# A change to a kernel

A Trainium2 kernel in raw Bass. Each change is traced through the code before it is run; then its result is given, and at the end why.

## The inputs

From the reference program:

~~~python
kernel_name = 'mk_gnn_preln_d2_gnn_r8_0da2e2'
~~~

The reference program's inputs, by name, type and shape:

~~~text
x: float32 [12500, 32]
src: int32 [200000]
dst: int32 [200000]
edge_attr_3: float32 [200000, 3]
L0_gnn_stn1_w: float32 [125, 1, 64]
L0_gnn_stn1_b: float32 [64]
L0_gnn_stn2_w: float32 [125, 64, 64]
L0_gnn_stn2_b: float32 [64]
L0_gnn_stn3_w: float32 [64, 64]
L0_gnn_stn3_b: float32 [64]
L0_gnn_stn4_w: float32 [64, 3]
L0_gnn_stn4_b: float32 [3]
L0_gnn_conv_w: float32 [125, 32, 32]
L0_gnn_conv_b: float32 [32]
L1_gnn_W_gat: float32 [32, 128]
L1_gnn_attn_l: float32 [4, 32]
L1_gnn_attn_r: float32 [4, 32]
L1_gnn_W_ih: float32 [96, 128]
L1_gnn_W_hh: float32 [96, 32]
L1_gnn_b_ih: float32 [96]
L1_gnn_b_hh: float32 [96]
~~~

## The kernel

This version passes the check below. Parts that the changes do not touch are left out, as marked.

~~~python
from contextlib import ExitStack
import concourse.bass as bass
from concourse import mybir
F32 = mybir.dt.float32
BF16 = mybir.dt.bfloat16
I32 = mybir.dt.int32
U32 = mybir.dt.uint32
ALU = mybir.AluOpType
ACT = mybir.ActivationFunctionType
X = mybir.AxisListType.X
P = 128
N = 12500
E = 200000
NB = -(-N // P)
NP = NB * P
NT = 1568
EP = P * NT
LAST = E - (P - 1) * NT
G = 8
# ... lines 20 to 26 left out
FEAT = 32
HID = 64
# ... lines 29 to 36 left out
TAIL = BROWS
# ... lines 38 to 48 left out
RING = 4
SET = 7
# ... lines 51 to 105 left out
def layer_norm_relu(dve, chain, act_turn, act_done, turn, out, x, tmp, stat):
# ... lines 107 to 115 left out
    dve.wait_ge(act_done, turn)
# ... lines 117 to 183 left out
def count_and_prefix(nc, c, d, sem):
# ... lines 185 to 189 left out
    with nc.Block() as block, ExitStack() as ctx:
# ... lines 191 to 197 left out
        follow, corner = sb("cnt_follow", [P, P]), sb("cnt_corner", [P, P])
# ... lines 199 to 215 left out
        def _(dve):
# ... lines 217 to 237 left out
            with dve.Fori(0, NG // 2) as i:
                for u in range(2):
                    dve.wait_ge(free, i * 2 + u + 1)
                    at = bass.ds((i * 2 + u) * G, G)
                    dve.tensor_tensor(lo_hot[:, u, :, :], bc(c.ramp_bf[:, :].unsqueeze(1), [P, G, P]),
                                      bc(c.src_lo[:, at].unsqueeze(2), [P, G, P]), ALU.is_equal).then_inc(made, 1)
                    dve.tensor_tensor(hi_hot[:, u, :, :], bc(c.ramp_bf[:, 0:NB].unsqueeze(1), [P, G, NB]),
                                      bc(c.src_hi[:, at].unsqueeze(2), [P, G, NB]), ALU.is_equal).then_inc(made, 1)
# ... lines 246 to 249 left out
            for k in range(0, NB, SET):
                at = slice(k, k + SET)
# ... lines 252 to 327 left out
        def _(pe):
# ... lines 329 to 335 left out
            def sums(k, cnt):
                pe.matmul(total[:, k * P:k * P + NB], c.ones[:, :], cnt, start=True, stop=True)
                pe.matmul(within[:, k * P:k * P + NB], c.after[:, :], cnt, start=True, stop=True).then_inc(counted, 1)
# ... lines 339 to 354 left out
            pe.transpose(turned[0:1, 2 * P:3 * P], most[:, :], c.ident[:, :]).then_inc(counted, 1)
# ... lines 356 to 363 left out
def sort_edges(nc, c, d, sem):
# ... lines 365 to 380 left out
    with nc.Block() as block, ExitStack() as ctx:
# ... lines 382 to 386 left out
        earlier = sb("rk_earlier", [P, 2, P])
        in_tile, before = sb("rk_in_tile", [P, 2, G]), sb("rk_before", [P, 2, G])
# ... lines 389 to 394 left out
        rows = ps("rk_rows_ps", [P, 2, G, P])
# ... lines 396 to 398 left out
        def _(dve):
            def hots(g, u):
                at = bass.ds(g * G, G)
                dve.tensor_tensor(lo_hot[:, u, :, :], bc(c.ramp_bf[:, :].unsqueeze(1), [P, G, P]),
                                  bc(c.src_lo[:, at].unsqueeze(2), [P, G, P]), ALU.is_equal).then_inc(hots_made, 1)
                dve.tensor_tensor(hi_hot[:, u, :, :], bc(c.ramp_bf[:, 0:NB].unsqueeze(1), [P, G, NB]),
                                  bc(c.src_hi[:, at].unsqueeze(2), [P, G, NB]), ALU.is_equal).then_inc(hots_made, 1)
            dve.memset(tail[:, :, :], -1.0).then_inc(tail_made, 1)
            dve.memset(blank[:, :, :], 0.0).then_inc(blank_made, 1)
            dve.memset(earlier[:, 0, :], 1.0).then_inc(earlier_made, 1)
            dve.tensor_copy(earlier[:, 1, :], c.before[:, :]).then_inc(earlier_made, 1)
# ... lines 410 to 413 left out
            with dve.Fori(0, NG // 2) as i:
                for u in range(2):
# ... lines 416 to 420 left out
                    for j in range(G):
# ... lines 422 to 427 left out
                        dve.tensor_tensor_reduce(junk_l[:, u, j, :], look[:, j % 2, 0:NB], hi_hot[:, u, j, :], 1.0, 0.0,
                                                 ALU.mult, ALU.add, before[:, u, j:j + 1]).then_inc(sums, 1)
# ... lines 430 to 445 left out
        def _(pe):
            def turn(g, u):
                pe.wait_ge(hots_made, g * 2 + 2)
                if not (isinstance(g, int) and g == 0):
                    pe.wait_ge(lo_ready, g * 4)
                for j in range(G):
                    last = pe.transpose(lo_ps[:, j, :], lo_hot[:, u, j, :], c.ident_bf[:, :])
                last.then_inc(turned, 1)
# ... lines 454 to 461 left out
            pe.matmul(run[:, 0:NB], c.ident[:, :], c.base[:, 0, :], start=True, stop=True).then_inc(updated, 1)
# ... lines 463 to 483 left out
        def _(act):
            def take_cols(g, u):
                act.activation(cols[:, u, :], c.src[:, bass.ds(g * G, G)], ACT.Copy).then_inc(cols_made, 1)
            def take_lo(u, q):
                act.activation(lo_t[:, u, 2 * q:2 * q + 2, :], lo_ps[:, 2 * q:2 * q + 2, :], ACT.Copy)\
# ... lines 489 to 491 left out
            act.activation(table[:, 0, :], run[:, 0:NB], ACT.Copy).then_inc(table_ready, 1)
# ... lines 493 to 495 left out
            with act.Fori(0, NG // 2) as i:
                for u in range(2):
# ... lines 498 to 501 left out
                    act.activation(rec[:, u, :, :], c.rec[:, bass.ds(g * G, G), :], ACT.Copy).then_inc(rec_ready, 1)
                    for k in range(G // 2):
                        act.wait_ge(updated, g * (G // 2) + k + 2)
                        act.activation(table[:, (k + 1) % 2, :], run[:, 0:NB], ACT.Copy).then_inc(table_ready, 1)
# ... lines 506 to 511 left out
        def _(pool):
            pool.wait_ge(tail_made, 1)
            for u in range(2):
                at = EP + u * (TAIL // 2)
                pool.dma_start(d.rec[at:at + TAIL // 2, :].rearrange("(p t) w -> p (t w)", p=P), tail[:, u, :])\
                    .then_inc(scattered[u], 16)
            with pool.Fori(0, NG // 2) as i:
# ... lines 519 to 529 left out
def block_loop(eng, passes, body, before=None, end=None):
    n = eng.value_load(passes, min_val=1, max_val=EP // BROWS + 1)
    with eng.Fori(0, n) as o:
        if before is not None:
            before(o)
        with eng.Fori(0, NB // 2) as h:
            for u in range(2):
                body(h * 2 + u, o * (NB // 2) + h, u)
        if end is not None:
            end(o)
class Offsets:
# ... lines 541 to 550 left out
    def step(self, dve, o):
# ... lines 552 to 556 left out
def hat_sides(act, c, pos, hat, sides, bend, bent, count, ready):
    for j, knot, scale in ((0, 0, -4.0), (4, 1, 4.0)):
        act.activation(hat[:, :, :, j], pos, ACT.Relu, bias=c.knots[:, knot:knot + 1], scale=scale)
    for k, knot, scale in ((0, 2, -4.0), (1, 3, 4.0)):
        act.activation(sides[:, :, :, k], pos, ACT.Relu, bias=c.knots[:, knot:knot + 1], scale=scale)
    act.activation(bend, pos, ACT.Abs, bias=c.knots[:, 3:4], scale=4.0).then_inc(bent, 1)
    act.wait_ge(bent, count)
    act.activation(hat[:, :, :, 2], bend, ACT.Relu, bias=c.knots[:, 0:1], scale=-1.0).then_inc(ready, 1)
def conv_of_ones(nc, c, d, sem, conv_out):
# ... lines 566 to 573 left out
    added = sem("c1_added")
# ... lines 575 to 582 left out
    with nc.Block() as block, ExitStack() as ctx:
# ... lines 584 to 593 left out
        wsb = sb("c1_w", [K, HID])
# ... lines 595 to 598 left out
        def _(sp):
# ... lines 600 to 603 left out
            def body(b, pair, u):
                sp.wait_ge(summed, pair * 2 + u + 1)
                sp.wait_ge(copied, (pair * 2 + u) * 2 + 2)
                off = sp.value_load(offsets.now[0:1, bass.ds(b, 1)], min_val=0, max_val=EP)
                sp.dma_start(rin[:, u, :, :], d.rec[bass.ds(off, BROWS), :].rearrange("(p t) w -> p t w", t=BT))\
                    .then_inc(loaded[u], 16)
            block_loop(sp, c.block_passes[:, 0:1], body, before=next_pass)
        @block.vector
        def _(dve):
            dve.memset(conv_out, 0.0).then_inc(cleared, 1)
# ... lines 614 to 616 left out
            dve.sem_inc(added, 2)
            def body(b, pair, u):
                item = pair * 2 + u
                def after_step(n):
                    dve.wait_ge(seq, item * steps + n)
                def make_mark(t):
                    w = slice(t, t + half)
                    dve.tensor_tensor(mark[:, u, w, :], bc(rel[:, w].unsqueeze(2), [P, half, P]),
                                      bc(c.ramp[:, :].unsqueeze(1), [P, half, P]), ALU.is_equal).then_inc(mark_made, 1)
                def make_basis(t):
                    w = slice(t, t + half)
                    dve.tensor_tensor(basis[:, u, w, :, :],
                                      bc(plane[:, u, w, :, :].rearrange("p t a b -> p t (a b)").unsqueeze(3),
                                         [P, half, 25, 5]),
                                      bc(hat[:, u, w, 2, :].unsqueeze(2), [P, half, 25, 5]), ALU.mult)\
                        .then_inc(basis_made, 1)
                dve.wait_ge(summed, item + 1)
                dve.wait_ge(loaded[u], pair * 16 + 16)
                dve.tensor_scalar(rel[:, :], rin[:, u, :, 0], c.first[:, bass.ds(b, 1)], None, ALU.subtract)\
                    .then_inc(seq, 1)
                after_step(1)
                make_mark(0)
                dve.wait_ge(sides_made, item + 1)
                for k in range(2):
                    dve.scalar_tensor_tensor(hat[:, u, :, :, 1 + 2 * k], hat[:, u, :, :, 4 * k], -2.0, sides[:, u, :, :, k],
                                             ALU.mult, ALU.add).then_inc(hats_made, 1)
                dve.wait_ge(hats_made, item * 2 + 2)
                dve.tensor_tensor(plane[:, u, :, :, :], bc(hat[:, u, :, 0, :].unsqueeze(3), [P, BT, 5, 5]),
                                  bc(hat[:, u, :, 1, :].unsqueeze(2), [P, BT, 5, 5]), ALU.mult).then_inc(seq, 1)
                make_mark(half)
                after_step(2)
                make_basis(0)
                make_basis(half)
                dve.wait_ge(mark_made, item * 2 + 2)
                dve.sem_inc(seq, 1)
            def next_pass(o):
                dve.wait_ge(kept, o * (NB * 16) + (NB * 16 + 32))
                offsets.step(dve, o)
            block_loop(dve, c.block_passes[:, 0:1], body, end=next_pass)
        @block.tensor
        def _(pe):
            pe.wait_ge(weight_loaded, 16)
            pe.matmul(back[0][0:1, 0:1], c.zeros[:, 0:1], c.zeros[:, 0:1], start=True, stop=True).then_inc(summed, 2)
            def mix(b, item, u):
                pe.wait_ge(added, item + 1)
                pe.matmul(back[u][:, 0:HID], c.ident[:, :],
                          conv_out[:, bass.ds(b, 1), :].rearrange("p b o -> p (b o)"), start=True, stop=False)
                pe.wait_ge(sums_taken, item + 3)
                pe.matmul(back[u][:, 0:HID], sums[:, u, :], wsb[:, :], start=False, stop=True).then_inc(mixed, 1)
            def body(b, pair, u):
                item = pair * 2 + u
                pe.wait_ge(sums_taken, item + 1)
                for t in range(BT):
                    if t % half == 0:
                        pe.wait_ge(mark_made, item * 2 + t // half + 1)
                        pe.wait_ge(basis_made, item * 2 + t // half + 1)
                    last = pe.matmul(acc[u][:, 0:P], basis[:, u, t, :, :].rearrange("p a b -> p (a b)"), mark[:, u, t, :],
                                     start=(t == 0), stop=(t == BT - 1))
                last.then_inc(summed, 1)
                if u == 1:
                    mix(b - 1, item - 1, 0)
                    mix(b, item, 1)
            block_loop(pe, c.block_passes[:, 0:1], body)
        @block.scalar
        def _(act):
# ... lines 682 to 687 left out
            def take(b, item, u):
                act.wait_ge(mixed, item + 1)
                act.activation(conv_out[:, bass.ds(b, 1), :].rearrange("p b o -> p (b o)"), back[u][:, 0:HID], ACT.Copy)\
                    .then_inc(added, 1)
            def prepare(b, pair, u):
# ... lines 693 to 695 left out
                act.activation(keep[:, u, :, 0:1], rin[:, u, :, 0:1], ACT.Copy).then_inc(copied, 1)
                act.activation(keep[:, u, :, 1:4], rin[:, u, :, 2:5], ACT.Copy).then_inc(copied, 1)
                hat_sides(act, c, rin[:, u, :, 2:5], hat[:, u, :, :, :], sides[:, u, :, :, :], bend[:, u, :, :], bent,
                          item + 1, sides_made)
            def store(b, pair, u):
# ... lines 701 to 705 left out
                off = act.value_load(offsets.now[0:1, bass.ds(b, 1)], min_val=0, max_val=EP)
                act.dma_start(d.rows[bass.ds(off, BROWS), HID:HID + KEEP].rearrange("(p t) w -> p t w", t=BT),
                              keep[:, u, :, :]).then_inc(kept, 16)
            def take_sums(item, u):
                act.wait_ge(summed, item + 3)
                act.activation(sums[:, u, :], acc[u][:, 0:P], ACT.Copy).then_inc(sums_taken, 1)
            n = act.value_load(c.block_passes[:, 0:1], min_val=1, max_val=EP // BROWS + 1)
            with act.Fori(0, n) as o:
# ... lines 714 to 716 left out
                with act.Fori(0, NB // 2 - 1) as h:
# ... lines 718 to 731 left out
def flow_conv(nc, c, d, sem, name, turn, table, width, feats, outs, weight, conv_out, moved):
    first_word = HID - width
    words = width + (KEEP if moved is None else 4)
    src_word = width
    gathered = c.gathered[turn]
    stored = c.stored[turn]
# ... lines 738 to 750 left out
    added = sem(f"{name}_added")
    weight_loaded = sem(f"{name}_weight")
    need_ready = sem(f"{name}_need_ready")
    cleared = sem(f"{name}_cleared")
    pieces = GW2 // 2
    slot = SLOT_OF[turn]
    tiles = RING * slot
    turns, slots = NT // tiles, NT // slot
    loads = 16 * (GW2 if moved is None else GW2 + 1)
# ... lines 760 to 765 stand in the diff
        b_pe_turn, b_act_turn = sem("mt_pe_turn"), sem("mt_act_turn")
        b_mixed, b_low, b_opened, b_deep, b_moved, b_rowed, b_stored, b_clear = (
            sem(f"mt_{x}") for x in ("mixed", "low", "opened", "deep", "moved", "rowed", "stored", "clear"))
    with nc.Block() as block, ExitStack() as ctx:
        sb, ps, _ = allocators(nc, ctx)
        ring = sb(f"{name}_ring", [P, RING, slot, width])
        at = sb(f"{name}_at", [P, 2, RING, slot], U32)
# ... lines 773 to 788 left out
        if moved is None:
            bias2 = sb("mt_bias2", [P, HID])
            w3, b3, b3_neg = sb("mt_w3", [HID, HID]), sb("mt_b3", [HID, 1]), sb("mt_b3_neg", [HID, 1])
            w4, b4 = sb("mt_w4", [HID, 3]), sb("mt_b4", [1, 3])
            v1, under1, over1, fall1, hid2 = (sb(f"mt_{n}", [P, HID]) for n in ("v1", "under1", "over1", "fall1", "hid2"))
            hid2_t, under2, over2, fall2, hid3 = (sb(f"mt_{n}", [HID, P]) for n in ("hid2_t", "under2", "over2", "fall2",
                                                                                 "hid3"))
            row, step = sb("mt_row", [P, 36]), sb("mt_step", [P, 4])
            turn_ps, deep_ps = ps("mt_turn_ps", [P, 512]), ps("mt_deep_ps", [P, 512])
        if moved is not None:
# ... lines 799 to 804 left out
        def _(pool):
            rows_v = d.rows[0:EP, first_word:HID].rearrange("(t p) w -> p t w", p=P)
            def take_places(t, h):
                pool.tensor_copy(at[:, h, :, :].rearrange("p u g -> p (u g)"), c.dst_at[:, bass.ds(t * tiles, tiles)])\
                    .then_inc(at_made, 1)
            def gather_slot(h, u):
                for j in range(slot):
                    pool.indirect_dma_start(
                        out=ring[:, u, j, :], out_offset=None, in_=table,
                        in_offset=bass.IndirectOffsetOnAxis(ap=at[:, h, u, j:j + 1], axis=0)).then_inc(gathered[u], 16)
            def store_slot(t, u):
                pool.wait_ge(gathered[u], t * (16 * slot) + 16 * slot)
                pool.sem_inc(pool_turn, 1)
                pool.dma_start(rows_v[:, bass.ds(t * tiles + u * slot, slot), :], ring[:, u, :, :]).then_inc(stored[u], 16)
# ... lines 819 to 834 left out
            with pool.Fori(0, (turns - 1) // 2 - (1 if turns % 2 else 0)) as i:
# ... lines 836 to 844 left out
        def _(sp):
            offsets.load(sp)
            if moved is None:
                sp.dma_start(bias2[:, :], broadcast_row(d.stn2_b, HID)).then_inc(b_loaded, 16)
                sp.dma_start(w3[:, :], d.stn3_w).then_inc(b_loaded, 16)
                sp.dma_start(b3[:, :], d.stn3_b.rearrange("(o a) -> o a", a=1)).then_inc(b_loaded, 16)
                sp.dma_start(w4[:, :], d.stn4_w).then_inc(b_loaded, 16)
                sp.dma_start(b4[:, :], d.stn4_b.rearrange("(a o) -> a o", a=1)).then_inc(b_loaded, 16)
            sp.dma_start(wsb[:, :, :], weight).then_inc(weight_loaded, 16)
            def load_windows(o, b):
                landed = sp.value_load(need[0:1, bass.ds(b, 1)], min_val=1, max_val=slots)
                sp.wait_ge(done, landed)
                sp.sem_inc(sp_turn, 1)
                for q in range(2):
                    sp.wait_ge(spread_made, (o * NB + b) * (2 * pieces) + (q + 1) * pieces)
                    for half in range(2):
                        _, offs = nc.values_load_multi_w_load_instructions(
                            offsets.now[0:1, bass.ds(b * NW + (q * 2 + half) * G, G)], engines=(sp.engine,),
                            min_val=0, max_val=EP,
                            skip_runtime_bounds_check_because="prefix sums of EP counts, kept under EP by a pass's step")
                        for w in range(G):
                            sp.dma_start(rin[:, q, half * G + w, :],
                                         d.rows[bass.ds(offs[w], P), first_word:first_word + words])\
                                .then_inc(loaded[q], 16)
                    if moved is not None:
                        sp.dma_start(trow[:, q, :, :].rearrange("p n k -> p (n k)"),
                                     bc(moved[bass.ds(b * P + q * GW2 * WN, GW2 * WN), :]
# ... lines 872 to 874 left out
            with sp.Fori(0, n) as o:
# ... lines 876 to 878 left out
                sp.wait_ge(spread_made, o * (NB * 2 * pieces) + 2 * pieces)
                sp.sem_inc(sp_turn, 1)
                with sp.Fori(0, NB) as b:
                    load_windows(o, b)
        @block.vector
        def _(dve):
            dve.memset(conv_out, 0.0).then_inc(cleared, 1)
            dve.tensor_copy(need[:, :], c.need[:, turn, :]).then_inc(need_ready, 1)
            dve.wait_ge(cleared, 1)
            dve.sem_inc(added, 1)
            dve.sem_inc(spread_made, 2 * pieces)
            if moved is None:
                dve.memset(row[:, :], 0.0).then_inc(b_clear, 1)
# ... lines 892 to 914 stand in the diff
                    dve.wait_ge(seq, m * steps + n)
                def make_spread(*ks):
                    for k in ks:
                        w = slice(k * 2, k * 2 + 2)
                        dve.tensor_tensor(spread[:, q, w, :, :], bc(mark[:, q, w, :].unsqueeze(2), [P, 2, feats, WN]),
# ... lines 920 to 927 stand in the diff
                                      ALU.is_equal).then_inc(seq, 1)
                def make_plane(h):
                    dve.tensor_tensor(plane[:, q, :, :, :], bc(h[:, :, 0, :].unsqueeze(3), [P, GW2, 5, 5]),
                                      bc(h[:, :, 1, :].unsqueeze(2), [P, GW2, 5, 5]), ALU.mult).then_inc(seq, 1)
                def make_basis(h):
                    for w in (slice(0, G), slice(G, GW2)):
                        dve.tensor_tensor(basis[:, q, w, :, :],
                                          bc(plane[:, q, w, :, :].rearrange("p g a b -> p g (a b)").unsqueeze(3),
                                             [P, G, 25, 5]),
                                          bc(h[:, w, 2, :].unsqueeze(2), [P, G, 25, 5]), ALU.mult)\
                            .then_inc(basis_made, 1)
                        if w.start == 0:
# ... lines 940 to 945 stand in the diff
                    h = rin[:, q, :, src_word + 4:src_word + 19].rearrange("p w (k j) -> p w k j", j=5)
                    make_plane(h)
                    after_step(1)
                    make_mark()
                    after_step(2)
                    make_basis(h)
                    after_step(3)
                    make_spread(*range(pieces))
# ... lines 954 to 960 left out
                dve.tensor_tensor(tsel[:, :, :, :].rearrange("p g r k -> p (g r) k"),
                                  bc(mark[:, q, :, :].rearrange("p g r -> p (g r)").unsqueeze(2), [P, GW2 * WN, 3]),
                                  trow[:, q, :, 0:3], ALU.mult).then_inc(seq, 1)
# ... lines 964 to 976 left out
                dve.scalar_tensor_tensor(hat[:, q, :, :, 1::2].rearrange("p g k j -> p (g k) j"),
                                         hat[:, q, :, :, 0::4].rearrange("p g k j -> p (g k) j"), -2.0,
                                         sides[:, q, :, :, :].rearrange("p g k j -> p (g k) j"),
                                         ALU.mult, ALU.add).then_inc(seq, 1)
                make_spread(6)
                after_step(8)
                make_plane(hat[:, q, :, :, :])
                make_spread(7)
                after_step(9)
# ... lines 986 to 998 stand in the diff
        @block.tensor
# ... lines 1000 to 1024 stand in the diff
                pe.sem_inc(b_moved, 1)
            def body(b, item, q):
                m = item * 2 + q
                for w in range(GW2):
                    pp = q * pieces + w // 2
                    if w % G == 0:
                        pe.wait_ge(basis_made, m * 2 + w // G + 1)
                    if w % 2 == 0:
                        pe.wait_ge(spread_made, (m + 2) * pieces + w // 2 + 1)
                        pe.wait_ge(taken, item * (2 * pieces) + pp + 1)
                    last = pe.matmul(acc[pp % BANKS][:, (w % 2) * WN * feats:(w % 2 + 1) * WN * feats],
                                     basis[:, q, w, :, :].rearrange("p a b -> p (a b)"),
# ... lines 1037 to 1044 stand in the diff
                for i in range(each):
                    for k in range(strips):
                        f = k * each + i
                        last = pe.matmul(mix[k * outs:(k + 1) * outs, 0:P], wsb[:, f, :], sums[:, f, :],
                                         start=(i == 0), stop=(i == each - 1))
                last.then_inc(mixed, 1)
                pe.wait_ge(added, item + 1)
                pe.matmul(back[:, 0:outs], c.ident[:, :],
                          conv_out[:, bass.ds(b, 1), :].rearrange("p b o -> p (b o)"), start=True, stop=False)
                pe.wait_ge(mixed_taken, item + 1)
                pe.matmul(back[:, 0:outs], mix_sb[0:strips * outs, :], stack, start=False, stop=True)\
# ... lines 1056 to 1104 stand in the diff
                act.sem_inc(b_copied, 1)
                act.sem_inc(b_opened, 1)
                act.sem_inc(b_rowed, 1)
                act.sem_inc(b_stored, 32)
            n = act.value_load(c.passes[0], min_val=1, max_val=EP // P)
            with act.Fori(0, n) as o:
                def take_sums(b, q):
                    item = o * NB + b
                    for pp in range(q * pieces, (q + 1) * pieces):
                        act.wait_ge(summed, item * (2 * pieces) + 2 * pieces + pp + 1)
                        act.activation(
# ... lines 1116 to 1123 stand in the diff
                    act.activation(mix_sb[0:strips * outs, :], mix[0:strips * outs, 0:P], ACT.Copy)\
                        .then_inc(mixed_taken, 1)
                    act.wait_ge(turned, item + 1)
                    act.activation(conv_out[:, bass.ds(b, 1), :].rearrange("p b o -> p (b o)"), back[:, 0:outs],
                                   ACT.Copy).then_inc(added, 1)
                def make_sides(b, q):
                    if moved is not None:
                        m = (o * NB + b) * 2 + q
                        act.wait_ge(placed, m + 1)
                        hat_sides(act, c, pos[:, q, :, :], hat[:, q, :, :, :], sides[:, q, :, :, :], bend[:, :, :], bent,
                                  m + 1, sides_made)
                def block_of(b):
                    make_sides(b, 1)
                    take_sums(b, 0)
                    if not (isinstance(b, int) and b == NB - 1):
# ... lines 1139 to 1153 stand in the diff
def broadcast_row(row, n):
    return bc(row.rearrange("(a n) -> a n", a=1), [P, n])
def elu(dve, chain, act_turn, act_done, turn, v, low):
    chain(dve.tensor_scalar(low, v, 0.0, None, ALU.min))
    dve.sem_inc(act_turn, 1)
    dve.wait_ge(act_done, turn)
    chain(dve.scalar_tensor_tensor(v, v, 0.0, low, ALU.max, ALU.add))
    chain(dve.tensor_scalar(v, v, -1.0, None, ALU.add))
def conv_to_hidden(nc, c, d, sem, name, hid, bias_dram, table):
    loaded, chain_sem = sem(f"{name}_loaded"), sem(f"{name}_chain")
    low_ready, exp_ready, stored, made = (sem(f"{name}_{x}") for x in ("low", "exp", "stored", "made"))
    with nc.Block() as block, ExitStack() as ctx:
        sb, _, _ = allocators(nc, ctx)
        low = sb(f"{name}_low_sb", [P, NB, HID])
        bias = sb(f"{name}_bias", [P, HID])
        @block.sync
        def _(sp):
            sp.dma_start(bias[:, :], broadcast_row(bias_dram, HID)).then_inc(loaded, 16)
            if table is not None:
                sp.wait_ge(made, 1)
                sp.dma_start(node_view(table, HID), hid).then_inc(stored, 16)
                sp.wait_ge(stored, 16)
        @block.scalar
        def _(act):
            act.wait_ge(low_ready, 1)
            act.activation(low[:, :, :], low[:, :, :], ACT.Exp).then_inc(exp_ready, 1)
        @block.vector
        def _(dve):
            chain = Chain(dve, chain_sem)
            chain(dve.tensor_scalar(c.rdeg[:, :], c.deg[:, :], 1.0, None, ALU.max))
            chain(dve.reciprocal(c.rdeg[:, :], c.rdeg[:, :]))
            chain(dve.tensor_tensor(hid, hid, bc(c.rdeg[:, :].unsqueeze(2), [P, NB, HID]), ALU.mult))
            dve.wait_ge(loaded, 16)
            chain(dve.tensor_tensor(hid, hid, bc(bias[:, :].unsqueeze(1), [P, NB, HID]), ALU.add))
            elu(dve, chain, low_ready, exp_ready, 1, hid, low[:, :, :])
            dve.sem_inc(made, 1)
def second_norm(nc, c, d, sem):
# ... lines 1191 to 1195 left out
    with nc.Block() as block, ExitStack() as ctx:
        sb, ps, _ = allocators(nc, ctx)
        bias = sb("n2_bias", [P, FEAT])
# ... lines 1199 to 1207 left out
        def _(sp):
            sp.dma_start(bias[:, :], broadcast_row(d.conv_b, FEAT)).then_inc(loaded, 16)
# ... lines 1210 to 1217 left out
        def _(act):
            act.wait_ge(var_ready, 1)
            act.activation(stat[:, 2, :], stat[:, 1, :], ACT.Sqrt).then_inc(std_ready, 1)
            for s in range(NB // SET):
# ... lines 1222 to 1224 left out
                act.activation(h_t[:, :], turned_ps[:, 0:cols], ACT.Copy).then_inc(copied, 1)
        @block.tensor
        def _(pe):
            pe.wait_ge(normed, 1)
            for s in range(NB // SET):
                if s:
                    pe.wait_ge(copied, s)
                for j in range(SET):
                    last = pe.transpose(turned_ps[:, j * P:(j + 1) * P], c.h[:, s * SET + j, :], c.ident[:, :])
# ... lines 1234 to 1242 left out
        def _(dve):
            chain = Chain(dve, chain_sem)
            dve.wait_ge(loaded, 64)
            chain(dve.tensor_tensor(c.sum3[:, :, :], c.sum3[:, :, :], bc(c.rdeg[:, :].unsqueeze(2), [P, NB, FEAT]),
                                    ALU.mult))
            chain(dve.tensor_tensor(c.sum3[:, :, :], c.sum3[:, :, :], bc(bias[:, :].unsqueeze(1), [P, NB, FEAT]),
# ... lines 1249 to 1251 left out
            for k in range(2):
                chain(dve.tensor_tensor(prod[:, k, :], wg[:, :], attn[:, k, :], ALU.mult))
# ... lines 1254 to 1264 left out
def attention_flow(nc, c, d, sem, out):
# ... lines 1266 to 1270 left out
    prod_made, summed, added = (sem(f"at_{x}") for x in ("prod_made", "summed", "added"))
# ... lines 1272 to 1282 left out
    with nc.Block() as block, ExitStack() as ctx:
# ... lines 1284 to 1300 left out
        bias = sb("gr_bias", [FEAT + 1, 2, H3])
        wg, wg_t, both = sb("gr_wg", [P, P]), sb("gr_wg_t", [P, P]), sb("gr_both", [P, P])
# ... lines 1303 to 1311 left out
        def _(sp):
            key_v = d.src_key[0:EP, :].rearrange("(s p j) w -> s p (j w)", p=P, j=AT_SLOT)
            rows_v = d.rows4[0:EP, :].rearrange("(s p j) w -> s p (j w)", p=P, j=AT_SLOT)
            def load_places(s, u):
                sp.dma_start(place[:, u, :].bitcast(F32), key_v[bass.ds(s, 1), :, :].rearrange("s p j -> (s p) j"))\
# ... lines 1317 to 1322 left out
            sp.dma_start(bias[FEAT:FEAT + 1, 0, :], d.b_ih.rearrange("(a f) -> a f", a=1)).then_inc(loaded, 16)
            sp.dma_start(bias[FEAT:FEAT + 1, 1, :], d.b_hh.rearrange("(a f) -> a f", a=1)).then_inc(loaded, 16)
            sp.wait_ge(wg_cleared, 1)
            for h in range(HEADS):
                at = slice(h * FEAT, (h + 1) * FEAT)
                sp.dma_start(wg[at, at], d.W_gat[:, at]).then_inc(wg_loaded, 16)
            n = sp.value_load(c.run_passes[0:1, 0:1], min_val=1, max_val=EP // RUN + 1)
            with sp.Fori(0, n) as o:
                sp.wait_ge(pass_begun, o + 1)
                sp.sem_inc(sp_turn, 1)
                with sp.Fori(0, AT_TURNS - 1) as t:
                    for u in range(AT_RING):
                        sp.wait_ge(gathered[u], t * (16 * AT_SLOT) + 16 * AT_SLOT)
                        sp.sem_inc(sp_turn, 1)
                        sp.dma_start(rows_v[bass.ds(t * AT_RING + u, 1), :, :].rearrange("s p w -> (s p) w"),
# ... lines 1338 to 1355 left out
        def _(pool):
# ... lines 1357 to 1380 left out
            with pool.Fori(0, n) as o:
# ... lines 1382 to 1385 left out
                with pool.Fori(0, lead) as t:
                    gather_turn(o, t)
                with pool.Fori(0, rest) as i:
                    gather_turn(o, i + lead)
                    load_runs(o, i, i + cover)
                with pool.Fori(rest, NB // 2) as i:
# ... lines 1392 to 1406 left out
        def _(dve):
# ... lines 1408 to 1428 left out
            chain(dve.tensor_tensor(whh_t[FEAT:FEAT + 1, 0:2 * FEAT], bias[FEAT:FEAT + 1, 0, 0:2 * FEAT],
                                    bias[FEAT:FEAT + 1, 1, 0:2 * FEAT], ALU.add))
            chain(dve.tensor_copy(whh_t[FEAT:FEAT + 1, 2 * FEAT:H3], bias[FEAT:FEAT + 1, 0, 2 * FEAT:H3]))
# ... lines 1432 to 1437 left out
            def scale(i, item):
                pair = bass.ds(i * 2, 2)
                dve.wait_ge(added, item * 2 + (NB + 2))
                dve.wait_ge(turned, item + 1)
                dve.tensor_copy(hs[:, :, :], c.h[:, pair, :]).then_inc(gate_seq, 1)
                dve.tensor_scalar(rden[:, :, :], c.acc[:, pair, P:P + HEADS], 1e-30, None, ALU.max).then_inc(gate_seq, 1)
                dve.wait_ge(gate_seq, item * gate_steps + 2)
                dve.reciprocal(rden[:, :, :], rden[:, :, :]).then_inc(gate_seq, 1)
                dve.wait_ge(gate_seq, item * gate_steps + 3)
                for v in range(2):
                    last = dve.tensor_tensor(xs[:, v, :, :],
                                             c.acc[:, bass.ds(i * 2 + v, 1), 0:P].rearrange("p b (h f) -> p (b h) f", h=HEADS),
                                             bc(rden[:, v, :].unsqueeze(2), [P, HEADS, FEAT]), ALU.mult)
                    if v == 0:
                        last.then_inc(gate_seq, 1)
                last.then_inc(scaled, 1)
            def gate(i, item):
# ... lines 1455 to 1457 left out
                dve.tensor_tensor(gap[:, :, :], g_ps[:, :, H3:P], rz[:, :, 0:FEAT], ALU.mult).then_inc(gate_seq, 1)
# ... lines 1459 to 1463 left out
                dve.tensor_tensor(gap[:, :, :], gap[:, :, :], rz[:, :, FEAT:2 * FEAT], ALU.mult).then_inc(gate_seq, 1)
# ... lines 1465 to 1474 left out
            def body(b, item, v):
# ... lines 1476 to 1487 left out
                dve.scalar_tensor_tensor(s, s, SLOPE, s, ALU.mult, ALU.max).then_inc(seq, 1)
# ... lines 1489 to 1502 left out
                dve.wait_ge(added, item + 1)
                den = c.acc[:, bass.ds(b, 1), P:P + HEADS].rearrange("p b h -> p (b h)")
                dve.tensor_tensor(den, den, weight[:, v, RUN, :], ALU.mult).then_inc(seq, 1)
# ... lines 1506 to 1520 left out
                dve.wait_ge(added, item + (NB - 1))
# ... lines 1522 to 1524 left out
            with dve.Fori(0, n) as o:
                dve.wait_ge(pass_begun, o + 1)
                dve.sem_inc(dve_turn, 1)
                def attend(i):
                    for v in range(2):
                        dve.wait_ge(run_loaded[v], i * 16 + 16)
                    dve.tensor_copy(run_at[:, :], runs[:, bass.ds(i * 2 + 2, 2)]).then_inc(run_at_made, 1)
# ... lines 1532 to 1549 left out
        def _(act):
            act.sem_inc(added, NB)
            def weigh(item, v):
                act.wait_ge(exp_ready, item * 2 + 2)
                act.activation(weight[:, v, :, :], weight[:, v, :, :], ACT.Exp).then_inc(exp_done, 1)
            def take(b, item, v):
                act.wait_ge(summed, item + 3)
                act.activation(c.acc[:, bass.ds(b, 1), 0:P].rearrange("p b f -> p (b f)"), sums[:, v, :], ACT.Copy)\
                    .then_inc(added, 1)
            def lift(item):
                act.wait_ge(turned, item + 2)
                act.activation(x_t[:, :, :].rearrange("p v n -> p (v n)"), x_ps[:, 0:2 * P], ACT.Copy)
                act.activation(h_t[0:FEAT, :, :].rearrange("p v n -> p (v n)"), h_ps[:, 0:2 * P], ACT.Copy).then_inc(copied, 1)
            def open_gates(item):
# ... lines 1564 to 1568 left out
                act.activation(decay[:, :, :], low[:, :, :], ACT.Exp).then_inc(decayed, 1)
# ... lines 1570 to 1585 left out
        def _(pe):
# ... lines 1587 to 1591 left out
            pe.transpose(w_ps[0:FEAT, P:P + H3], whh[:, :], c.ident[0:H3, 0:H3]).then_inc(w_turned, 1)
# ... lines 1593 to 1629 left out
    d.hid_table, d.feat_table, d.move = dram("hid_table", [NP, HID]), dram("feat_table", [NP, 36]), dram("move", [NP, 4])
    d.rows = dram("rows", [EP + TAIL, RWORDS])
# ... lines 1632 to 1650 left out
        c.ident, c.before, c.after = sb("ident", [P, P]), sb("before", [P, P]), sb("after", [P, P])
        c.stack2, c.stack4 = sb("stack2", [P, P // 2]), sb("stack4", [P, P // 4])
        c.ones, c.zeros = sb("ones", [P, P]), sb("zeros", [P, P], BF16)
        c.x, c.h = sb("x_sb", [P, NB, FEAT]), sb("h", [P, NB, FEAT])
        c.deg, c.rdeg = sb("deg", [P, NB]), sb("rdeg", [P, NB])
# ... lines 1656 to 1702 left out
~~~

## The check

Each version is built for the chip and then run in the instruction-level simulator with its race detector on. The run must end, and the outputs must be finite and agree with the reference within bounds. A version can fail by a data race, a semaphore race, a deadlock, NaN or inf, wrong values, a read of memory that it has not written, or a refusal by the build. The simulator fills memory that was never written with NaN and refuses most reads of bytes that still belong to an earlier tile.

## Change 1, to the kernel above

~~~diff
--- before.py
+++ after.py
@@ -760,6 +760,10 @@
     steps = 4 if moved is None else 9
     placed, bent, sides_made = sem(f"{name}_placed"), sem(f"{name}_bent"), sem(f"{name}_sides_made")
     pair = 2 * WN * feats
+    head = 3 if moved is None else 1
+    def earlier(f, b, item, n):
+        if moved is None and not (isinstance(b, int) and b < n):
+            f(b - n, item - n)
     if moved is None:
         b_loaded, b_neg, b_scaled, b_bent, b_lifted, b_hidden, b_turned, b_copied = (
             sem(f"mt_{x}") for x in ("loaded", "neg", "scaled", "bent", "lifted", "hidden", "turned", "copied"))
@@ -892,23 +896,20 @@
                 dve.memset(step[:, :], 0.0).then_inc(b_clear, 1)
                 dve.wait_ge(b_loaded, 16 * 5)
                 dve.tensor_scalar(b3_neg[:, :], b3[:, :], -1.0, None, ALU.mult).then_inc(b_neg, 1)
-            def follow(k, item, at):
-                if moved is not None:
-                    return
-                if at == (0, 3):
-                    dve.wait_ge(added, item + 2)
-                    dve.scalar_tensor_tensor(v1[:, :], conv_out[:, bass.ds(k, 1), :].rearrange("p b o -> p (b o)"),
-                                             c.rdeg[:, bass.ds(k, 1)], bias2[:, :], ALU.mult, ALU.add).then_inc(b_scaled, 1)
-                elif at == (1, 1):
-                    dve.wait_ge(b_lifted, item * 2 + 2)
-                    dve.wait_ge(b_turned, item + 1)
-                    dve.scalar_tensor_tensor(hid2[:, :], over1[:, :], -1.0, fall1[:, :], ALU.add, ALU.add)\
-                        .then_inc(b_hidden, 1)
-                elif at == (1, 7):
-                    dve.wait_ge(b_opened, item * 2 + 3)
-                    dve.wait_ge(b_moved, item + 1)
-                    dve.scalar_tensor_tensor(hid3[:, :], over2[:, :], -1.0, fall2[:, :], ALU.add, ALU.add)\
-                        .then_inc(b_deep, 1)
+            def scale(k, item):
+                dve.wait_ge(added, item + 2)
+                dve.scalar_tensor_tensor(v1[:, :], conv_out[:, bass.ds(k, 1), :].rearrange("p b o -> p (b o)"),
+                                         c.rdeg[:, bass.ds(k, 1)], bias2[:, :], ALU.mult, ALU.add).then_inc(b_scaled, 1)
+            def hide(k, item):
+                dve.wait_ge(b_lifted, item * 2 + 2)
+                dve.wait_ge(b_turned, item + 1)
+                dve.scalar_tensor_tensor(hid2[:, :], over1[:, :], -1.0, fall1[:, :], ALU.add, ALU.add)\
+                    .then_inc(b_hidden, 1)
+            def deepen(k, item):
+                dve.wait_ge(b_opened, item * 2 + 3)
+                dve.wait_ge(b_moved, item + 1)
+                dve.scalar_tensor_tensor(hid3[:, :], over2[:, :], -1.0, fall2[:, :], ALU.add, ALU.add)\
+                    .then_inc(b_deep, 1)
             def body(b, item, q):
                 m = item * 2 + q
                 def after_step(n):
@@ -920,8 +921,8 @@
                                           bc(rin[:, q, w, 0:feats].unsqueeze(3), [P, 2, feats, WN]), ALU.mult)\
                             .then_inc(spread_made, 1)
                         dve.wait_ge(spread_made, (m + 2) * pieces + k + 1)
-                        if not (isinstance(b, int) and b == 0):
-                            follow(b - 1, item - 1, (q, k))
+                        if (q, k) == (0, 1):
+                            earlier(deepen, b, item, 3)
                 def make_mark():
                     dve.tensor_tensor(mark[:, q, :, :], bc(rel[:, :].unsqueeze(2), [P, GW2, WN]),
                                       c.window_ramp[:, 2 * q:2 * q + 2, :, :].rearrange("p a g r -> p (a g) r"),
@@ -940,6 +941,7 @@
                             dve.wait_ge(basis_made, m * 2 + 1)
                 dve.wait_ge(loaded[q], (item + 1) * loads)
                 dve.wait_ge(summed, m * pieces + pieces)
+                earlier(hide if q else scale, b, item, 2)
                 dve.tensor_scalar(rel[:, :], rin[:, q, :, src_word], c.first[:, bass.ds(b, 1)], None, ALU.subtract)\
                     .then_inc(seq, 1)
                 if moved is None:
@@ -986,13 +988,14 @@
                 make_basis(hat[:, q, :, :, :])
             n = dve.value_load(c.passes[0], min_val=1, max_val=EP // P)
             with dve.Fori(0, n) as o:
-                for q in range(2):
-                    body(0, o * NB, q)
-                with dve.Fori(1, NB) as b:
+                for b in range(head):
                     for q in range(2):
                         body(b, o * NB + b, q)
-                for k in range(2 * pieces):
-                    follow(NB - 1, o * NB + NB - 1, divmod(k, pieces))
+                with dve.Fori(head, NB) as b:
+                    for q in range(2):
+                        body(b, o * NB + b, q)
+                for f, back_by in ((deepen, 3), (scale, 2), (hide, 2), (deepen, 2), (scale, 1), (hide, 1), (deepen, 1)):
+                    earlier(f, NB, o * NB + NB, back_by)
                 offsets.step(dve, o)
                 dve.tensor_scalar(need[:, :], need[:, :], float(slots), float(slots), ALU.add, ALU.min)\
                     .then_inc(need_ready, 1)
@@ -1000,25 +1003,22 @@
         def _(pe):
             pe.sem_inc(summed, 2 * pieces)
             pe.wait_ge(weight_loaded, 16)
-            def follow(item, k, at):
-                if moved is not None:
-                    return
-                if at == (1, 2):
-                    pe.wait_ge(b_hidden, item + 1)
-                    pe.wait_ge(b_copied, item + 1)
-                    pe.sem_inc(b_pe_turn, 1)
-                    pe.transpose(turn_ps[0:HID, 0:P], hid2[:, :], c.ident[:, :]).then_inc(b_turned, 1)
-                elif at == (1, 4):
-                    pe.wait_ge(b_copied, item + 2)
-                    pe.wait_ge(b_opened, item * 2 + 1)
-                    pe.sem_inc(b_pe_turn, 1)
-                    pe.matmul(deep_ps[0:HID, 0:P], w3[:, :], hid2_t[:, :], start=True, stop=True).then_inc(b_mixed, 1)
-                elif at == (2, 0):
-                    pe.wait_ge(b_deep, item + 1)
-                    pe.wait_ge(b_rowed, item * 3 + 1)
-                    pe.matmul(turn_ps[:, 2 * P:2 * P + 3], hid3[:, :], w4[:, :], start=True, stop=False)
-                    pe.matmul(turn_ps[:, 2 * P:2 * P + 3], c.ones[0:1, :], b4[:, :], start=False, stop=True)\
-                        .then_inc(b_moved, 1)
+            def turn(k, item):
+                pe.wait_ge(b_hidden, item + 1)
+                pe.wait_ge(b_rowed, item * 3 + 1)
+                pe.wait_ge(b_copied, item + 1)
+                pe.sem_inc(b_pe_turn, 1)
+                pe.transpose(turn_ps[0:HID, 0:P], hid2[:, :], c.ident[:, :]).then_inc(b_turned, 1)
+            def third(k, item):
+                pe.wait_ge(b_copied, item + 2)
+                pe.wait_ge(b_opened, item * 2 + 1)
+                pe.sem_inc(b_pe_turn, 1)
+                pe.matmul(deep_ps[0:HID, 0:P], w3[:, :], hid2_t[:, :], start=True, stop=True).then_inc(b_mixed, 1)
+            def shift(k, item):
+                pe.wait_ge(b_deep, item + 1)
+                pe.matmul(turn_ps[:, 2 * P:2 * P + 3], hid3[:, :], w4[:, :], start=True, stop=False)
+                pe.matmul(turn_ps[:, 2 * P:2 * P + 3], c.ones[0:1, :], b4[:, :], start=False, stop=True)\
+                    .then_inc(b_moved, 1)
             if moved is None:
                 pe.wait_ge(b_loaded, 16 * 5)
                 pe.sem_inc(b_turned, 1)
@@ -1037,8 +1037,10 @@
                                      spread[:, q, w, :, :].rearrange("p f n -> p (f n)"), start=True, stop=True)
                     if w % 2:
                         last.then_inc(summed, 1)
-                        if not (isinstance(b, int) and b == 0):
-                            follow(item - 1, b - 1, (q, w // 2))
+                        if (q, w // 2) == (0, 2):
+                            earlier(turn, b, item, 2)
+                        elif (q, w // 2) == (0, 5):
+                            earlier(third, b, item, 2)
             def after(b, item):
                 pe.wait_ge(taken, (item + 1) * (2 * pieces) + BANKS)
                 each = feats // strips
@@ -1056,49 +1058,48 @@
                     .then_inc(turned, 1)
             n = pe.value_load(c.passes[0], min_val=1, max_val=EP // P)
             with pe.Fori(0, n) as o:
-                for q in range(2):
-                    body(0, o * NB, q)
-                after(0, o * NB)
-                with pe.Fori(1, NB) as b:
+                def block_of(b):
                     for q in range(2):
                         body(b, o * NB + b, q)
                     after(b, o * NB + b)
-                    follow(o * NB + b - 1, b - 1, (2, 0))
-                for k in range(2 * pieces + 1):
-                    follow(o * NB + NB - 1, NB - 1, divmod(k, pieces))
+                    earlier(shift, b, o * NB + b, 2)
+                for b in range(head):
+                    block_of(b)
+                with pe.Fori(head, NB) as b:
+                    block_of(b)
+                for back_by in (2, 1):
+                    for f in (turn, third, shift):
+                        earlier(f, NB, o * NB + NB, back_by)
         @block.scalar
         def _(act):
             act.sem_inc(taken, BANKS)
-            def follow(k, item, at):
-                if moved is not None:
-                    return
-                if at == (0, 5):
-                    act.wait_ge(b_scaled, item + 1)
-                    act.activation(under1[:, :], v1[:, :], ACT.Relu, scale=-1.0).then_inc(b_bent, 1)
-                    act.activation(over1[:, :], v1[:, :], ACT.Relu).then_inc(b_lifted, 1)
-                    act.wait_ge(b_bent, item + 1)
-                    act.activation(fall1[:, :], under1[:, :], ACT.Exp, scale=-1.0).then_inc(b_lifted, 1)
-                elif at == (1, 2):
-                    act.wait_ge(b_turned, item + 2)
-                    act.activation(hid2_t[:, :], turn_ps[0:HID, 0:P], ACT.Copy).then_inc(b_copied, 1)
-                elif at == (1, 4):
-                    act.wait_ge(b_mixed, item + 1)
-                    act.activation(under2[:, :], deep_ps[0:HID, 0:P], ACT.Relu, bias=b3_neg[:, 0:1], scale=-1.0)\
-                        .then_inc(b_low, 1)
-                    act.activation(over2[:, :], deep_ps[0:HID, 0:P], ACT.Relu, bias=b3[:, 0:1]).then_inc(b_opened, 1)
-                    act.wait_ge(b_low, item + 1)
-                    act.activation(fall2[:, :], under2[:, :], ACT.Exp, scale=-1.0).then_inc(b_opened, 1)
-                elif at == (2, 0):
-                    act.wait_ge(b_stored, item * 32 + 32)
-                    act.activation(row[:, 0:FEAT], c.h[:, bass.ds(k, 1), :].rearrange("p b f -> p (b f)"), ACT.Copy)\
-                        .then_inc(b_rowed, 1)
-                    act.wait_ge(b_moved, item + 2)
-                    act.activation(row[:, FEAT:FEAT + 3], turn_ps[:, 2 * P:2 * P + 3], ACT.Copy).then_inc(b_rowed, 1)
-                    act.activation(step[:, 0:3], turn_ps[:, 2 * P:2 * P + 3], ACT.Copy).then_inc(b_rowed, 1)
-                    act.wait_ge(b_rowed, item * 3 + 4)
-                    rows = bass.ds(k * P, P)
-                    act.dma_start(d.feat_table[rows, :], row[:, :]).then_inc(b_stored, 16)
-                    act.dma_start(d.move[rows, :], step[:, :]).then_inc(b_stored, 16)
+            def lift(k, item):
+                act.wait_ge(b_scaled, item + 1)
+                act.activation(under1[:, :], v1[:, :], ACT.Relu, scale=-1.0).then_inc(b_bent, 1)
+                act.activation(over1[:, :], v1[:, :], ACT.Relu).then_inc(b_lifted, 1)
+                act.wait_ge(b_bent, item + 1)
+                act.activation(fall1[:, :], under1[:, :], ACT.Exp, scale=-1.0).then_inc(b_lifted, 1)
+            def copy_turned(k, item):
+                act.wait_ge(b_turned, item + 2)
+                act.activation(hid2_t[:, :], turn_ps[0:HID, 0:P], ACT.Copy).then_inc(b_copied, 1)
+            def lift_deep(k, item):
+                act.wait_ge(b_mixed, item + 1)
+                act.activation(under2[:, :], deep_ps[0:HID, 0:P], ACT.Relu, bias=b3_neg[:, 0:1], scale=-1.0)\
+                    .then_inc(b_low, 1)
+                act.activation(over2[:, :], deep_ps[0:HID, 0:P], ACT.Relu, bias=b3[:, 0:1]).then_inc(b_opened, 1)
+                act.wait_ge(b_low, item + 1)
+                act.activation(fall2[:, :], under2[:, :], ACT.Exp, scale=-1.0).then_inc(b_opened, 1)
+            def store_rows(k, item):
+                act.wait_ge(b_stored, item * 32 + 32)
+                act.activation(row[:, 0:FEAT], c.h[:, bass.ds(k, 1), :].rearrange("p b f -> p (b f)"), ACT.Copy)\
+                    .then_inc(b_rowed, 1)
+                act.wait_ge(b_moved, item + 2)
+                act.activation(row[:, FEAT:FEAT + 3], turn_ps[:, 2 * P:2 * P + 3], ACT.Copy).then_inc(b_rowed, 1)
+                act.activation(step[:, 0:3], turn_ps[:, 2 * P:2 * P + 3], ACT.Copy).then_inc(b_rowed, 1)
+                act.wait_ge(b_rowed, item * 3 + 4)
+                rows = bass.ds(k * P, P)
+                act.dma_start(d.feat_table[rows, :], row[:, :]).then_inc(b_stored, 16)
+                act.dma_start(d.move[rows, :], step[:, :]).then_inc(b_stored, 16)
             if moved is None:
                 act.wait_ge(b_neg, 1)
                 act.wait_ge(b_clear, 2)
@@ -1116,8 +1117,12 @@
                             sums[:, :, pp * 2 * WN:(pp + 1) * 2 * WN].rearrange("p f (k n) -> p k f n", n=WN),
                             acc[pp % BANKS][:, 0:pair].rearrange("p (k f n) -> p k f n", k=2, n=WN), ACT.Copy)\
                             .then_inc(taken, 1)
-                        if not (isinstance(b, int) and b == 0):
-                            follow(b - 1, item - 1, (q, pp - q * pieces))
+                        if pp == 3:
+                            earlier(copy_turned, b, item, 2)
+                        elif pp == 7:
+                            earlier(lift_deep, b, item, 2)
+                        elif pp == 12:
+                            earlier(lift, b, item, 1)
                 def take_block(b):
                     item = o * NB + b
                     act.wait_ge(mixed, item + 1)
@@ -1139,15 +1144,16 @@
                         make_sides(b + 1, 0)
                     take_sums(b, 1)
                     take_block(b)
-                    if not (isinstance(b, int) and b == 0):
-                        follow(b - 1, o * NB + b - 1, (2, 0))
+                    earlier(store_rows, b, o * NB + b, 2)
                 make_sides(0, 0)
-                block_of(0)
-                with act.Fori(1, NB - 1) as b:
+                for b in range(head):
+                    block_of(b)
+                with act.Fori(head, NB - 1) as b:
                     block_of(b)
                 block_of(NB - 1)
-                for k in range(2 * pieces + 1):
-                    follow(NB - 1, o * NB + NB - 1, divmod(k, pieces))
+                for f, back_by in ((copy_turned, 2), (lift_deep, 2), (lift, 1), (store_rows, 2),
+                                   (copy_turned, 1), (lift_deep, 1), (store_rows, 1)):
+                    earlier(f, NB, o * NB + NB, back_by)
             if moved is None:
                 act.wait_ge(b_stored, n * (NB * 32) + 32)
                 act.sem_inc(b_act_turn, 1)
~~~

### Trace

1. Hunks in order.
 - Setup: `head` (3 when `moved is None`, else 1) and `earlier(f, b, item, n)`.
 - DVE: `follow` split into `scale` (reads conv_out, writes v1), `hide` (writes hid2) and `deepen` (writes hid3).
 - DVE call sites: `deepen` at (q,k)=(0,1) with lag 3; `scale` at the start of q=0 and `hide` at the start of q=1, both lag 2. Loops start at `head`, with a drain list after them.
 - PE: `turn` gains the `b_rowed` wait and `shift` loses it. `turn` follows piece 2 and `third` follows piece 5 of q=0, lag 2. `shift` comes after `after(b)`, lag 2.
 - Act: `copy_turned` at pp 3, `lift_deep` at pp 7 (both lag 2), `lift` at pp 12 (lag 1), `store_rows` at block end (lag 2).
 - Buffers: v1, under1, over1, fall1, hid2, hid2_t, under2, over2, fall2, hid3, row, step, turn_ps, deep_ps and the `b_*` semaphores.

2. Constants. `make_spread(6)` and `make_spread(7)` with slices of G=8 fix GW2=16 and pieces=8. pp runs 0..7 for q=0 and 8..15 for q=1, so pp 3, 7 and 12 are each hit once per block. NB = ceil(12500/128) = 98.

3. Names. Does `def turn` in the PE function shadow the `turn` parameter harmfully? The printed PE body uses `c.passes[0]` and never indexes by `turn`. The DVE line `c.need[:, turn, :]` lies in another function with no local `turn`. `earlier` closes over `moved`. `hide if q else scale` has q as a Python int. Harmless.

4. Indices. With int b=2, `earlier(.., 2)` gives k=0. In `Fori(3, NB)`, b-3 >= 0. The drain passes NB=98, giving k=95..97. Each function must run once per k. `scale`: b=2..97 gives 0..95, drain adds 96 and 97. `deepen`: b=3..97 gives 0..94, drain 95, 96, 97. `lift`: b=1..97 gives 0..96, drain 97. `turn`, `third`, `shift`, `copy_turned`, `lift_deep` and `store_rows`: 0..95, then 96 and 97. Every count is 98 per pass, so the `item`-based thresholds stay in step into the next pass.

5. Deadlock, middle trip b=10. Act at block 10, pp 12 runs `lift(9)`, waiting for `scale(9)`, which sits in DVE body(11,0). Can DVE get there? Its start wait is `summed >= m*pieces+pieces` with m=22: 184. That is the initial 16, plus 160 for items 0..9, plus 8: only q=0 of item 10, which act has already taken. Loading q=0 of item 11 on sp needs spread_made >= 11*16+8 = 184, that is, through q=0 of item 10. `scale(9)` waits added >= 11, meaning `take_block(9)`, already behind act. This closes.

6. PE at block 10, after piece 2: `turn(8)` waits for `hide(8)` in DVE body(10,1). That start wait is summed >= 21*8+8 = 176, all of items 0..9, met. `hide(8)` waits b_lifted >= 18, `lift(8)` at act block 9, pp 12, fed by `scale(8)` in body(10,0). Its b_turned >= 9 is `turn(7)` in block 9. `turn(8)` also waits b_rowed >= 25: initial 1 plus eight triples, so `store_rows(7)` at the end of act block 9. That waits for `shift(7)` at the end of PE block 9, which waits for `deepen(7)` in DVE body(10,0), k=1. `deepen(7)` needs b_opened >= 17 (`lift_deep(7)`, act block 9, pp 7) and b_moved >= 8 (`shift(6)`, PE block 8 end). None of these needs PE past block 10 piece 2, so no cycle forms.

7. `third(8)` after piece 5 waits b_copied >= 10, which is `copy_turned(8)` after act pp 3. That needs PE piece 3, already issued. `lift_deep(8)` after pp 7 needs `third(8)` only. At block end, act's `store_rows(8)` waits for `shift(8)`, which waits for `deepen(8)` in DVE body(11,0). That body needs `lift_deep(8)` and `shift(7)`, both earlier. Act's `take_block(10)` precedes `store_rows(8)`, so PE's `after(10)` is not held.

8. First trips. Block 0 has no follower and block 1 only `lift(0)`, fed by body(2,0). Block 2: `turn(0)` needs b_rowed >= 1 and b_copied >= 1, the initial increments. `shift(0)` at block 2 end is fed by body(3,0), k=1: the first register trip, `deepen` with b-3=0.

9. Last trips. Act block 97, pp 12: `lift(96)` needs `scale(96)`. In the DVE drain this follows `deepen(95)`, which needs `lift_deep(95)` (act block 97, pp 7) and `shift(94)` (PE block 96 end). Then `hide(96)`; PE tail `turn(96)`, needing `store_rows(95)`; act tail `copy_turned(96)`, `lift_deep(96)`; DVE `deepen(96)`, `scale(97)`; act `lift(97)`, `store_rows(96)`; DVE `hide(97)`; PE `turn(97)`, needing `store_rows(96)`, which act issues before `copy_turned(97)`. `shift(96)` precedes it on PE. The orders agree through `store_rows(97)`.

10. v1 and fall1/over1. `scale(i+1)` overwrites v1 after `hide(i)` waited b_lifted >= 2i+2, and `fall1` itself follows the b_bent wait, so both readers of v1 are complete. `lift(i+1)` overwrites over1/fall1 after b_scaled for `scale(i+1)`, behind `hide(i)` in the DVE stream. The Trainium skill's PSUM page says the VectorE queue is strict FIFO. In the tight drain place, `deepen(96)` between them waits on a chain that starts at `hide(96)`'s completion.

11. turn_ps, one bank. The removed `b_rowed` wait in `shift(i)`: could it write beside act's `store_rows(i-1)` reading columns 2P..2P+3? `turn(i)`, earlier on PE, waits `b_rowed >= item*3+1`, covering all three copies of item i-1. Beside `copy_turned(i)`, which reads columns 0:P of the bank? `shift(i)` waits b_deep, reached through `lift_deep(i)` and `third(i)`, which waited b_copied. `turn(i+1)` against `store_rows(i)`: the new `b_rowed` wait orders it. The skill asks for guarding by bank, and these waits do so.

12. Others. hid2: `hide(i)` waits for `turn(i-1)`. hid2_t: `copy_turned(i)` waits for `turn(i)`, behind `third(i-1)`; the skill says matmuls complete in program order. deep_ps: b_opened >= 2i+1 covers both reads. over2/fall2: `lift_deep(i)` waits `third(i)`, behind `shift(i-1)`, which waited for `deepen(i-1)`. hid3: b_moved >= i+1. row/step: b_stored >= 32i+32, the full count of both earlier DMAs.

13. conv_out block k is next written in the following pass, after act's `lift(k)` waited for `scale(k)`. With `moved` given, head=1 and `earlier` does nothing, so loops match the old ones. No buffer is added and operands keep their engines. Each `b_*` compute semaphore keeps one incrementing engine in the loop.

14. Forecast: no fault found. The riskiest access is the transpose in `turn` writing turn_ps, closed by `pe.wait_ge(b_rowed, item * 3 + 1)` before it. The remaining risk is register or range handling of the longer expressions, which the printed lines do not decide. A pass is expected.

Verdict before the run: it passes the check (chance of passing: 88 in 100).

### Result

The version passed the check. It also gave the right result on a Trainium2 chip.

## Why change 1 passed

A near version failed with a data race:

~~~text
PsumBankConflict: PSUM bank conflict (core 0): PE WRITE(mt_turn_ps) and the earlier Activation READ(mt_turn_ps) both use PSUM bank 6, partitions 0-31, and nothing orders them: the earlier instruction is Activation instruction #3114 and engine PE is only synchronized with Activation instructions through #3110.
Prior Instruction I-5052 : ACT Activation out=[dt.float32@mt_step_set:[[4, 128], [1, 3]]] in=[dt.float32@mt_turn_ps_set+256:[[512, 128], [1, 3]], 0, 1, 0] func=ActivationFunctionType.Copy  update:S[mt_rowed]++1
[cut]
~~~

From that version to this one:

~~~diff
--- before.py
+++ after.py
@@ -1006,4 +1006,5 @@
             def turn(k, item):
                 pe.wait_ge(b_hidden, item + 1)
+                pe.wait_ge(b_rowed, item * 3 + 1)
                 pe.wait_ge(b_copied, item + 1)
                 pe.sem_inc(b_pe_turn, 1)
@@ -1016,5 +1017,4 @@
             def shift(k, item):
                 pe.wait_ge(b_deep, item + 1)
-                pe.wait_ge(b_rowed, item * 3 + 1)
                 pe.matmul(turn_ps[:, 2 * P:2 * P + 3], hid3[:, :], w4[:, :], start=True, stop=False)
                 pe.matmul(turn_ps[:, 2 * P:2 * P + 3], c.ones[0:1, :], b4[:, :], start=False, stop=True)\
~~~

The easiest place to break is the PSUM bank of `turn_ps`. PE writes columns 0 to P in `turn` and columns from 2 * P in `shift`, while Activation reads both parts. The Trainium skill's PSUM page gives the rule: two engines must be kept apart by bank and quadrant, even at disjoint columns.

In the kernel before the change, the Activation order protected the transpose. The rows of item i-1 were copied at (2, 0), before the lifts of item i at (0, 5). Waiting on `b_hidden` therefore also waited, through `b_lifted`, for those copies. The change moves `lift` to lag 1 at pp 12 and `store_rows` to lag 2 at the block end. `lift(i)` now precedes `store_rows(i-1)`, so `b_hidden` no longer covers it.

`pe.wait_ge(b_rowed, item * 3 + 1)` in `turn` restores the order: the initial 1 plus three copies for each earlier item. It also serves the later `shift` on the same queue.

The near version waited only in `shift`. Its message names an Activation read of `mt_turn_ps` at +256 into `mt_step_set`, the last copy in `store_rows`. The PE write is only named by tensor. By the printed code it is the transpose in `turn`: `turn` and `shift` hold the PE writes to `turn_ps`, and `shift` had the wait.

The trace in hindsight. The forecast was right. Step 11 decided it: "the new `b_rowed` wait orders it" covers `turn(i+1)` against `store_rows(i)`, and the near version's conflict bears this out. Step 6 had the count: 25 is the initial 1 plus eight triples, items 0 to 7. The thresholds 184, 176, 18, 17 and 10 recount correctly. The trace did not say why the transpose was safe before the change, namely the `lift` and `store_rows` order on Activation. The result settles the open doubt of step 14 about the builder's handling of registers and ranges. No verdict rested on a left-out line.

To carry over. When follow-up stages on several engines get different lags, check for each PSUM bank they share whether a wait used to cover another stage only through issue order. The wait must stand before the first write to that bank, even if it touches other columns.
